# A change to a kernel

A Trainium2 kernel in raw Bass. Each change is traced through the code before it is run; then its result is given, and at the end why.

## The inputs

The reference program's inputs, by name, type and shape:

~~~text
x: float32 [8, 112, 256]
ctx_1024: float32 [8, 375, 256]
mask_1xSxS2_ik0: int32 [1, 112, 375]
mask_BxSxS2_ik1: int32 [8, 112, 375]
g_xattn: float32 [4]
g_ffn: float32 [4]
L0_xattn_qkv_w: float32 [768, 256]
L0_xattn_qkv_b: float32 [768]
L0_xattn_sa_out_w: float32 [256, 256]
L0_xattn_sa_out_b: float32 [256]
L0_xattn_in_proj_w: float32 [768, 256]
L0_xattn_in_proj_b: float32 [768]
L0_xattn_mha_out_w: float32 [256, 256]
L0_xattn_mha_out_b: float32 [256]
L0_xattn_lin1_w: float32 [1024, 256]
L0_xattn_lin1_b: float32 [1024]
L0_xattn_lin2_w: float32 [256, 1024]
L0_xattn_lin2_b: float32 [256]
L0_xattn_ln1_g: float32 [256]
L0_xattn_ln1_b: float32 [256]
L0_xattn_ln2_g: float32 [256]
L0_xattn_ln2_b: float32 [256]
L0_xattn_ln3_g: float32 [256]
L0_xattn_ln3_b: float32 [256]
L0_ffn_W_r: float32 [256, 256]
L0_ffn_W_k: float32 [256, 256]
L0_ffn_W_v: float32 [256, 256]
L0_ffn_mu_r: float32 [256]
L0_ffn_mu_k: float32 [256]
L1_xattn_Wq: float32 [256, 128]
L1_xattn_bq: float32 [128]
L1_xattn_Wk: float32 [256, 128]
L1_xattn_bk: float32 [128]
L1_xattn_Wv: float32 [256, 128]
L1_xattn_bv: float32 [128]
L1_xattn_Wo: float32 [128, 256]
L1_xattn_bo: float32 [256]
L1_ffn_gate_w: float32 [16, 256]
L1_ffn_Wg: float32 [16, 512, 256]
L1_ffn_Wu: float32 [16, 512, 256]
L1_ffn_Wd: float32 [16, 256, 512]
L1_ffn_Ws_g: float32 [512, 256]
L1_ffn_Ws_u: float32 [512, 256]
L1_ffn_Ws_d: float32 [256, 512]
L2_xattn_Wq: float32 [256, 256]
L2_xattn_bq: float32 [256]
L2_xattn_Wk: float32 [256, 256]
L2_xattn_bk: float32 [256]
L2_xattn_Wv: float32 [256, 256]
L2_xattn_bv: float32 [256]
L2_xattn_Wo: float32 [256, 256]
L2_xattn_bo: float32 [256]
L2_ffn_ln1_w: float32 [2, 256]
L2_ffn_ln1_b: float32 [2, 256]
L2_ffn_ln2_w: float32 [2, 256]
L2_ffn_ln2_b: float32 [2, 256]
L2_ffn_wq: float32 [2, 256, 256]
L2_ffn_wk: float32 [2, 256, 256]
L2_ffn_wv: float32 [2, 256, 256]
L2_ffn_wo: float32 [2, 256, 256]
L2_ffn_bq: float32 [2, 256]
L2_ffn_bk: float32 [2, 256]
L2_ffn_bv: float32 [2, 256]
L2_ffn_bo: float32 [2, 256]
L2_ffn_gate_w: float32 [2, 256, 8]
L2_ffn_gate_b: float32 [2, 8]
L2_ffn_e_w1: float32 [2, 8, 256, 1024]
L2_ffn_e_b1: float32 [2, 8, 1024]
L2_ffn_e_w2: float32 [2, 8, 1024, 256]
L2_ffn_e_b2: float32 [2, 8, 256]
L3_xattn_w_q: float32 [256, 1024]
L3_xattn_w_k: float32 [256, 1024]
L3_xattn_w_v: float32 [256, 1024]
L3_xattn_w_o: float32 [1024, 256]
L3_ffn_w_gate: float32 [1024, 256]
L3_ffn_w_up: float32 [1024, 256]
L3_ffn_w_down: float32 [256, 1024]
~~~

## The kernel

This version passes the check below. Parts that the changes do not touch are left out, as marked.

~~~python
from contextlib import ExitStack
import numpy as np
import concourse.bass as bass
from concourse import mybir
F32 = mybir.dt.float32
BF16 = mybir.dt.bfloat16
I32 = mybir.dt.int32
U32 = mybir.dt.uint32
ALU = mybir.AluOpType
ACT = mybir.ActivationFunctionType
AX_X = mybir.AxisListType.X
B, T, C = 8, 112, 256
S2 = 375
P = 128
# ... lines 15 to 27 left out
MAX_OF = -(-B * T // P)
TOK_SLOTS = 4
MAX_CHUNKS = (B * T * TOP2 + E2 * (P - 1)) // P
MIN_TURNS = -(-B * T * TOP2 // (P * TOK_SLOTS))
MAX_TURNS = -(-MAX_CHUNKS // TOK_SLOTS)
# ... lines 33 to 35 left out
ROWS = ["sa_b", "ln1_g", "ln1_b", "l0_bv", "l0_bo", "ln2_g", "ln2_b", "lin2_b", "ln3_g", "ln3_b",
# ... lines 37 to 44 left out
    def at(self, it, r=0, j=0):
# ... lines 46 to 60 left out
class Attention:
    def __init__(self, tiles, heads, d, keys, key_tiles, wq, wk, wv, bq=None, bk=None, bv=None,
# ... lines 63 to 70 left out
        self.steps = heads // self.group
        self.stay = 2 if self.paired and not self.whole_pairs else 1
        self.wq, self.wk, self.wv, self.bq, self.bk, self.bv = wq, wk, wv, bq, bk, bv
        self.mask, self.guard, self.scale = mask, guard, float(d) ** -0.5
# ... lines 75 to 77 left out
    def rows(self, s, j):
# ... lines 79 to 85 left out
def flamingo(nc, A, out):
    ctx = ExitStack()
    with ctx:
# ... lines 89 to 106 left out
        rows = sb("rows", [P, len(ROWS), C])
# ... lines 108 to 133 left out
        ids = sb("seq_experts", [T, B, TOP2], I32)
        b1q = sb("moe_b1", [P, SEQ_SLOTS, FF // P])
        tok_slot = sb("token_slots", [T, PAIRS], U32)
        tok_ids = sb("chunk_experts", [1, MAX_TURNS * TOK_SLOTS + 1], I32)
        tok_base = sb("chunk_rows", [1, MAX_TURNS * TOK_SLOTS + 4], I32)
# ... lines 139 to 147 left out
        LB = 4864
        arena = sb("arena", [P, LANES * LB])
# ... lines 150 to 184 left out
        off = {}
        for j in range(LANES):
# ... lines 187 to 190 left out
            off["n"] = at["n"] - 256 - j * LB
            E_odd.append(arena[:, j * LB + off["n"] + T:j * LB + off["n"] + T + S2])
            y.append(cut(arena, 256)[0:T, :])
            xT.append(three(cut(arena, 2 * T), 2))
            off["q"] = at["n"] - j * LB
# ... lines 196 to 198 left out
            off["e"] = at["n"] - j * LB
            E.append(cut(arena, 4 * T))
            off["p"] = at["n"] - j * LB
            PT.append(cut(arena, 4 * T))
            ga.append(arena[0:T, j * LB + off["e"]:j * LB + off["e"] + 512])
            off["s"] = at["n"] - j * LB
            spread.append(cut(arena, P)[0:T, :])
            at["n"] += at["n"] % 2
            off["c"] = at["n"] - j * LB
            cT.append(three(cut(arena, 2 * S2), 2))
            off["w"] = at["n"] - j * LB
            wide.append(cut(arena, 1024))
            accs.append(three(arena[0:T, j * LB + off["w"] + 256:j * LB + off["w"] + 256 + 2 * C], 2))
            assert at["n"] <= (j + 1) * LB, at["n"] - j * LB
        assert 2 * 2 * 4 * T <= off["e"] * 1
# ... lines 214 to 216 left out
        PT_all = lanes[:, :, off["p"]:off["p"] + 4 * T]
        PT_odd = [lanes[:, :, off["w"] + 2 * T:off["w"] + 5 * T],
                  stream[:, 24 * P:24 * P + LANES * 3 * T].rearrange("p (j w) -> p j w", j=LANES)]
        inv_all, OT_all = lanes[:, :, off["n"]:off["n"] + T], lanes[:, :, off["w"]:off["w"] + 8 * T]
# ... lines 221 to 234 left out
        n += LANES * FF
        x_rows = [[stream[0:T, n + j * 2 * C:n + j * 2 * C + C] for j in range(LANES)], xn]
        x_steps = [[stream[0:T, n + j * 2 * C + C:n + (j + 1) * 2 * C] for j in range(LANES)], y]
        assert n + LANES * 2 * C <= 8192
        assert off["w"] + 1024 + 20 * LANES <= LB
        tinies = [tiny, three(arena[0:T, off["w"] + 1024:off["w"] + 1024 + 20 * LANES], 20)]
        gate_bank, up_bank = [bank[0], bank[5], bank[2]], [bank[1], bank[6], bank[3]]
        x_turn_bank, turn_banks = [bank_bf[3], bank_bf[4]], [[bank_bf[4], bank_bf[4]], [bank_bf[4], bank_bf[3]]]
        down_banks = [[bank[7], bank[7]], [bank[7], bank[6]]]
        proj3_bank = [bank[7], bank[0], bank[2], bank[3]]
        gate_rows = [[arena[0:E2, j * LB + at_:j * LB + at_ + T] for j in range(LANES)]
                     for at_ in (off["s"], off["c"] + 520)]
        gate_rows_all = [lanes[0:E2, :, at_:at_ + T] for at_ in (off["s"], off["c"] + 520)]
        acc_pairs = [[lanes[0:T, 2 * h:2 * h + 2, off["w"] + 256 + it * C:off["w"] + 256 + (it + 1) * C]
                      for h in range(2)] for it in range(ITERS)]
        h2w = [three(arena[:, j * LB + off["c"]:j * LB + off["c"] + 2 * KC * T], 2) for j in range(LANES)]
        n = off["c"] + 72
        hrow = [three(arena[0:T, j * LB + n:j * LB + n + 2 * C], 2) for j in range(LANES)]
        n += 2 * C
        picks = arena[0:T, n:n + P].rearrange("t (g e) -> t g e", e=E2)
        picks_of = arena[0:T, n:n + P].rearrange("t (b k e) -> t b k e", k=TOP2, e=E2)
        before = arena[0:T, LB + n:LB + n + T]
        steps = arena[0:1, LB + n + T:LB + n + T + 30]
        groups_before = arena[:, 2 * LB + n:2 * LB + n + P]
        n += 3 * LB
        chunks_before = arena[0:E2, n:n + P]
        chunks_upto, whole = arena[0:E2, n + P:n + P + E2], arena[0:E2, n + P + E2:n + P + E2 + MAX_OF]
        of_expert = arena[:, n + P + 15:n + P + 15 + E2]
        assert n + P + 15 + E2 <= 3 * LB + off["w"]
        count = arena[:, 2048:2048 + T]
        place = arena[0:T, LB + 2048:LB + 2048 + P].rearrange("t (g e) -> t g e", e=E2)
        placef = arena[0:T, 2 * LB + 2048:2 * LB + 2048 + PAIRS]
# ... lines 267 to 272 stand in the diff
        SPARE = E2 * MAX_OF
        tok_hid = [arena[:, s * LB + 2048:s * LB + 2048 + 8 * P] for s in range(2)]
        tok_x = [arena[:, (2 + s) * LB + 2048:(2 + s) * LB + 2048 + C] for s in range(2)]
        tok_xT = [three(arena[:, (2 + s) * LB + 2048 + C:(2 + s) * LB + 2048 + 2 * C], 2) for s in range(2)]
        tok_y = [arena[:, (2 + s % 2) * LB + 2048 + (2 + s // 2) * C:(2 + s % 2) * LB + 2048 + (3 + s // 2) * C]
                 for s in range(TOK_SLOTS)]
        tok_got = stream[0:T, 4096:8192].rearrange("t (i j k c) -> t i j k c", i=ITERS, j=LANES, k=TOP2)
        def col(name, i=0, n=1):
            at_ = 0
            for k, v in COLS.items():
                if k == name:
                    return cols[:, at_ + i:at_ + i + n]
                at_ += v
        def row(name, n=T):
            return rows[0:n, ROWS.index(name), :]
        def row2(l, name, n=T):
            return rows[0:n, l * len(ROWS2) + ROWS2.index(name), :]
        NORM_A, NORM_B, NORM_A2, NORM_B2 = range(4)
        def f_norms(l):
            return (0, 2, 4, 5) if l == 0 else (0, 1, 2, 3)
        def norm_counts(n, of_x=1):
            m = n - of_x
            return dict(stats_done=m, var_ready=m, veps_ready=2 * m, rstd_ready=2 * m, normed=n)
        def attn_counts(a):
            m, g = a.tiles, a.tiles * a.steps
            return dict(kq_out=m, v_out=m, k_ready=0 if a.whole_pairs else m, q_ready=m, v_ready=m, scores=g,
                        v_split=m if a.paired else 0, rowmin_ready=g, probs=g, probs_turned=g, probs_T=g, probs_rest_T=g, probs_used=g,
                        rinv_ready=m * (2 if a.guard else 1), rinv_spread=m, rinv_out=m, rinv_T=m, o_T=m)
        def twice(r, j):
            return E_odd[j] if r % 2 else E[j]
        def turned_wide(r):
            return PT_odd[0] if r % 2 else PT_all
# ... lines 305 to 308 left out
        def no_mask(j):
            return zero_col[0:T, :].broadcast_to([T, S2])
# ... lines 311 to 347 left out
        p_m.append(phase(MAX_TURNS, lanes=1, tok_turned=TOK_SLOTS, tok_xT=TOK_SLOTS, tok_h_out=2 * TOK_SLOTS,
                         tok_gelu=2 * TOK_SLOTS, tok_y_out=TOK_SLOTS, tok_y_kept=TOK_SLOTS))
# ... lines 350 to 372 left out
        s_tw = [make(f"token_moe_weights_loaded{s}") for s in range(TOK_SLOTS)]
        s_xr = [make(f"token_rows_loaded{s}") for s in range(2)]
        s_yst = [make(f"token_outputs_stored{s}") for s in range(2)]
        s_route, s_rmm, s_tokadd, s_scat, s_zero, s_rconst, s_tid, s_picks, s_wo0 = (make(n) for n in (
# ... lines 377 to 392 left out
        def x_means(v, u, group):
# ... lines 394 to 396 left out
            turn_of = bass.ds(group * LANES, LANES)
# ... lines 398 to 400 left out
        def x_rstds(g, u, group):
            turn_of = bass.ds(group * LANES, LANES)
            wait_first(g, s_xveps, u + 1)
            g.tensor_tensor(x_rstd[:, turn_of], x_veps[:, turn_of], minus_half[0:T, :], ALU.pow).then_inc(s_xrstd, 1)
        def x_norm(v, k, p, it, dst):
            wait_first(v, s_xrstd, it + (use[k] + 1))
            for j in range(LANES):
                b = it * LANES + j
                v.tensor_scalar(dst(j), x_at(it, j), x_mean[:, bass.ds(b, 1)], x_rstd[:, bass.ds(b, 1)],
# ... lines 410 to 412 left out
        def norm_stats(v, p, it, r, src, ready=None):
# ... lines 414 to 437 left out
        def turn(pe, p, it, r, rn, src, idle=0, free=None):
# ... lines 439 to 494 left out
        def attend_tensor(pe, a, p, it, rx, keys_of, keys_ready, onto=None, free=None, ahead=0, last_step=None):
            def keys_queries(m, j):
# ... lines 497 to 503 left out
                else:
                    pe.wait_ge(*p["rowmin_ready"].at(it, m * a.steps - 1, j))
# ... lines 506 to 520 left out
            def scores_of(r):
                m, s = r // a.steps, r % a.steps
                for j in range(LANES):
                    rows = a.rows(s, j)
# ... lines 525 to 530 left out
                    if a.whole_pairs:
                        lhs, rhs = qT[j][rows, 0, :], split[j][rows, :, :]
                    else:
                        lhs = split[j][rows, a.odd(s, 0), :] if a.paired else qT[j][rows, 0, :]
                        rhs = kT[j][rows, 0:a.keys]
                    pe.matmul(bank_s[j][0:T, 0:a.group * a.keys], lhs, rhs, start=True, stop=True)\
                        .then_inc(p["scores"].sem, 1)
            def turn_probs(r):
                m, s = r // a.steps, r % a.steps
# ... lines 540 to 553 left out
            def outputs_of(r):
                m, s = r // a.steps, r % a.steps
# ... lines 556 to 562 left out
                for first in range(0, LANES, a.strips):
                    for i in range(n):
                        for j in range(first, min(first + a.strips, LANES)):
                            t, rows = 0 if a.whole_pairs else i, a.rows(s, j)
                            if a.paired:
                                e, f = a.odd(s, i), t * P + rows.start
                                v = a.by_parity[j][0:a.key_w, e, f:f + a.strip]
                            else:
                                v = V[j][0:a.key_w, t, rows]
                            last = pe.matmul(outs[rows, j * T:(j + 1) * T], v, a.turned(r)[0:a.key_w, j, i * T:(i + 1) * T],
# ... lines 573 to 586 left out
            for m in range(a.tiles):
                for s in range(a.steps):
                    r = m * a.steps + s
                    if s >= 2:
                        outputs_of(r - 2)
                    if s + 1 < a.steps:
# ... lines 593 to 627 left out
        def attend_vector(v, a, p, it, between=None, ahead=0, last_step=None):
# ... lines 629 to 647 left out
            def keep_v(m, j):
# ... lines 649 to 653 left out
                else:
                    bv = a.bv[0:a.key_w, m * P:(m + 1) * P].unsqueeze(1).broadcast_to([a.key_w, a.key_tiles, P])
# ... lines 656 to 668 left out
            def keep_rest(r):
# ... lines 670 to 672 left out
                if a.whole_pairs:
                    if r % a.steps + 1 < a.steps and (between is None or r not in between):
# ... lines 675 to 681 left out
            def invert_sums(m):
                v.wait_ge(*p["probs"].at(it, (m + 1) * a.steps - 1, LANES - 1))
# ... lines 684 to 689 left out
            def scale_heads(m):
                v.wait_ge(*p["probs_used"].at(it, (m + 1) * a.steps - 1))
# ... lines 692 to 700 left out
            for m in range(a.tiles):
                for s in range(a.steps):
                    r = m * a.steps + s
                    if s:
                        keep_rest(r - 1)
                    if s + 1 < a.steps:
# ... lines 707 to 728 left out
        def attend_scalar(act, a, p, it, ahead=0, own=()):
# ... lines 730 to 739 left out
            def exps(r, j):
                act.wait_ge(*p["rowmin_ready"].at(it, r, j))
                for i in range(a.group):
                    ks, h, n = slice(i * a.keys, (i + 1) * a.keys), a.head(r % a.steps, j, i), r % 2 * 2 + i
# ... lines 744 to 747 left out
            def keep_probs(r):
                if a.whole_pairs and r % a.steps + 1 < a.steps and r not in own:
# ... lines 750 to 765 left out
            for m in range(a.tiles):
                for s in range(a.steps):
                    r = m * a.steps + s
# ... lines 769 to 785 left out
        def attend_gpsimd(g, a, p, it, between=None):
            for m in range(a.tiles):
                if a.paired:
                    for j in range(LANES):
                        g.wait_ge(*p["v_ready"].at(it, m, j))
                        n = a.key_tiles
                        g.tensor_tensor(a.by_parity[j][0:a.key_w, :, 0:n * P].rearrange("s e (k f) -> s e k f", k=n),
                                        V[j][0:a.key_w, 0:n, :].unsqueeze(1).broadcast_to([a.key_w, 2, n, P]),
                                        parity_row[0:a.key_w, :, :].unsqueeze(2).broadcast_to([a.key_w, 2, n, P]),
# ... lines 795 to 798 left out
                for j in range(LANES):
                    last = g.tensor_copy(three(spread[j], a.heads),
                                         rinv[:, j, 0:a.heads].unsqueeze(2).broadcast_to([T, a.heads, a.d]))
# ... lines 802 to 809 left out
        def project_out(pe, p, it, r, w, ready, onto=False, stop=True, lanes_of=range(LANES), to=bank_s):
# ... lines 811 to 813 left out
                for c in range(n):
                    last = pe.matmul(to[j][0:T, 0:C], OT[j][:, c, :], w[:, c, :], start=(c == 0 and not onto),
                                     stop=(stop and c == n - 1))
                last.then_inc(p["proj_out"].sem, 1)
        def x_at(it, j):
            return X[:, it * LANES + j, :]
        def add_gated(v, p, it, src, gate, ready):
            for j in range(LANES):
                v.wait_ge(*ready(j))
                v.scalar_tensor_tensor(x_at(it, j), src(j), gates[0:T, gate:gate + 1], x_at(it, j), ALU.mult,
                                       ALU.add).then_inc(p["x_added"].sem, 1)
        at["n"] = 0
        xnT_all = cut(arena, KC * B * T).rearrange("p (k b t) -> p k b t", k=KC, b=B)
        hbuf = [arena[:, at["n"] + h * 4 * T:at["n"] + (h + 1) * 4 * T] for h in range(2)]
        assert at["n"] + 8 * T <= off["c"]
        xn_all = cut(arena, B * C)[0:T, :].rearrange("t (b c) -> t b c", b=B)
        sel = cut(arena, CAP * P)[0:T, :].rearrange("t (c g) -> t c g", c=CAP)
        selw = cut(arena, CAP * P)[0:T, :].rearrange("t (g c) -> t g c", c=CAP)
        n = off["c"] + 2 * S2
        expert_rows = arena[0:T, n:n + 2 * B * C].rearrange("s (b h f) -> s b h f", b=B, h=2)
        at["n"] = n + 2 * B * C
        assert at["n"] <= LB + off["c"]
        taken = cut(arena, KC * E1 * B * CAP).rearrange("p (k e n) -> p k e n", k=KC, e=E1)
        eo = cut(arena, E1 * C)[0:T, :].rearrange("s (e c) -> s e c", e=E1)
        selT = cut(arena, B * 2 * T)[0:T, :].rearrange("s (b h t) -> s b h t", b=B, h=2)
        assert at["n"] <= 3 * LB + off["c"]
        score = cut(arena, B * E1)[0:T, :].rearrange("t (b e) -> t b e", b=B)
        scoreT, scoreT2 = cut(arena, T), cut(arena, T)
        top16, topi16, topf = cut(arena, 16), cut(arena, 16, U32), cut(arena, CAP)
        rsc = cut(arena, 4 * LANES)[0:T, :].rearrange("t (n j) -> t n j", n=4)
        assert at["n"] <= LANES * LB, at["n"]
# ... lines 845 to 852 stand in the diff
                    three(region[:, n + 2048:n + 3072], 4))
        def moe_slot(s):
            if s < 2:
                return (three(stream[:, s * 4096:s * 4096 + 2048], 2),
                        three(stream[:, s * 4096 + 2048:s * 4096 + 4096], 8))
            n = (s - 2) * 2 * LB
            return three(arena[:, n:n + 2048], 2), three(arena[:, n + LB:n + LB + 2048], 8)
        def seq_hid(s):
            return arena[:, s * LB + 2048:s * LB + 2048 + 8 * T]
        ctx_turn = {"l0": 0, "l1": 1, "l2": 2, "l3": 3}
        def ctx_ready(which):
            return lambda it, j: (s_ctx[j], it * 16 + (ctx_turn[which] * ITERS * 16 + 16))
        end = {k: (v.sem, v.base + n) for k, (v, n) in {
            "l0x": (p_l0x["x_added"], B), "l0f": (p_l0f["x_added"], B), "l1x": (p_l1x["x_added"], B),
            "sh": (p_sh["added"], B), "l2x": (p_l2x["x_added"], B), "l3x": (p_l3x["x_added"], B),
            "l3f": (p_l3f["x_added"], B), "f0": (p_f[0]["acc_ready"], B), "f1": (p_f[1]["acc_ready"], B),
            "m1": (p_m[1]["added"], ITERS * SEQ_ITEMS)}.items()}
        block = ctx.enter_context(nc.Block())
        @block.sync
        def _(sp):
            def load(dst, src, s):
                sp.dma_start(dst, src).then_inc(s, 16)
            def weight(dst, name, s):
                load(dst, A[name].rearrange("(k p) n -> p k n", p=P), s)
            def context(which, it, j, before=None):
                if before is not None:
                    sp.wait_ge(*before)
                load(cT[j], A["ctxT"][:, it * LANES + j, :].rearrange("(k p) s -> p k s", p=P), s_ctx[j])
            load(X[:, 0:LANES, :], A["x"][0:LANES].rearrange("b t c -> t b c"), s_x)
            load(ident[:, :], A["identity"], s_x)
            load(cols[:, :], A["columns"], s_x)
            load(gates[:, :], A["gates"].partition_broadcast(P), s_x)
            for dst, name in ((w_sv, "l0_wsv"), (w_so, "l0_wso")):
                weight(dst, name, s_wl0)
            load(rows[:, 0:7, :], A["rows"][0:7].partition_broadcast(P), s_wl0)
            load(X[:, LANES:, :], A["x"][LANES:].rearrange("b t c -> t b c"), s_raw3)
            for dst, name in ((w_q0, "l0_wq"), (w_k0, "l0_wk"), (w_v0, "l0_wv")):
                weight(dst, name, s_wl3)
            for j in range(LANES):
                context("l0", 0, j)
            load(rows[:, 7:, :], A["rows"][7:].partition_broadcast(P), s_const)
            load(causal[:, :], A["causal"], s_const)
            load(iota[:, :], A["iota"], s_const)
            load(iota8[:, :], A["iota8"].partition_broadcast(T), s_const)
            load(gate_b[:, :, :], A["moe_gate_b"].partition_broadcast(T), s_const)
            for dst, name in ((w_o0, "l0_wo"), (w_l1, "l0_w1"), (w_l2, "l0_w2"), (w_r, "l0_wr"),
                              (w_k, "l0_wkk"), (w_v, "l0_wvv"), (w_q1, "l1_wq"), (w_k1, "l1_wk"),
                              (w_v1, "l1_wv"), (w_o1, "l1_wo")):
                weight(dst, name, s_wo0)
            for dst, name in ((w_sg, "ws_g"), (w_su, "ws_u"), (w_sd, "ws_d"), (w_gate1, "l1_gate"),
                              (w_q2, "l2_wq"), (w_k2, "l2_wk"), (w_v2, "l2_wv"), (w_o2, "l2_wo"),
# ... lines 904 to 911 stand in the diff
                load(wg, A["e_wg"][e].rearrange("(k p) n -> p k n", p=P), s_ew[s])
                load(wu, A["e_wu"][e].rearrange("(k p) n -> p k n", p=P), s_ew[s])
                load(wd, A["e_wd"][e].rearrange("(k p) n -> p k n", p=P), s_ew[s])
            for s in range(2):
                expert(s, s)
            for j in range(LANES):
                context("l0", 1, j, p_l0x["v_out"].at(0, a0.tiles - 1, j))
            sp.wait_ge(*end["l0x"])
            load(maskb[0].bitcast(I32), A["mask1"][0], s_const)
            for j in range(LANES):
                context("l1", 0, j, p_l0x["v_out"].at(1, a0.tiles - 1, j))
            for j in range(LANES):
                context("l1", 1, j, p_l1x["v_out"].at(0, a1.tiles - 1, j))
            sp.wait_ge(*end["l1x"])
            load(rows[:, 0:2 * len(ROWS2), :], A["rows2"].partition_broadcast(P), s_rows2)
            for e in range(2, EX_SLOTS):
                expert(e, e)
            def rows_of_turn(i):
                sp.wait_ge(s_stored, 16 * EX_SLOTS * (i + 1))
                for e in range(i * EX_SLOTS, (i + 1) * EX_SLOTS):
                    h, n = e // HALF_E, e % HALF_E
                    load(expert_rows[n * CAP:(n + 1) * CAP, :, h, :], scratch[e].rearrange("b c f -> c b f"), s_rows_in)
            sp.wait_ge(s_selTk, B)
            for i in range(1, E1 // EX_SLOTS):
                for s in range(EX_SLOTS):
                    sp.wait_ge(*p_ex["e_out"].at(i - 1, 0, s))
                    expert(i * EX_SLOTS + s, s)
            for i in range(E1 // EX_SLOTS):
                rows_of_turn(i)
            for j in range(LANES):
                context("l2", 0, j)
            def chosen(l, s, sem, e):
                w1, w2 = moe_slot(s)
                load(w1, A["moe_w1"][l, bass.ds(e, 1)].rearrange("o (k p) n -> p (o k) n", p=P), sem)
                load(w2, A["moe_w2"][l, bass.ds(e, 1)].rearrange("o (k p) n -> p (o k) n", p=P), sem)
                load(b1q[:, s, :], A["moe_b1"][:, l, bass.ds(e * E2, E2)], sem)
            sp.wait_ge(*end["sh"])
            for it in range(ITERS):
                for j in range(LANES):
                    if it:
# ... lines 952 to 958 stand in the diff
            load(raw3[1], A["raw_u"], s_raw3)
            for dst, name in ((w_q3, "l3_wq"), (w_k3, "l3_wk"), (w_v3, "l3_wv"), (w_o3, "l3_wo")):
                weight(dst, name, s_wl3)
            for dst, name in ((w_f[1][0], "f1_wq"), (w_f[1][1], "f1_wk"), (w_f[1][2], "f1_wv"),
                              (w_f[1][3], "f1_wo"), (w_f[1][4], "f1_gate")):
                weight(dst, name, s_wf1)
            for dst, name in ((before, "before"), (steps, "steps"), (groups_before, "groups_before"),
                              (chunks_before, "chunks_before"), (chunks_upto, "chunks_upto"), (whole, "whole"),
                              (of_expert, "of_expert")):
                load(dst, A[name], s_rconst)
            def chunk_expert(it, r):
                e = sp.value_load(tok_ids[0:1, bass.ds(it * TOK_SLOTS + r, 1)], min_val=0, max_val=E2 - 1)
                chosen(0, r, s_tw[r], e)
            sp.wait_ge(s_tid, 2)
            turns = sp.value_load(tok_ids[0:1, MAX_TURNS * TOK_SLOTS:MAX_TURNS * TOK_SLOTS + 1], min_val=MIN_TURNS,
                                  max_val=MAX_TURNS)
            chunk_expert(0, 0)
            chunk_expert(0, 1)
            sp.wait_ge(s_scat, 16 * PAIRS)
            for r in range(2, TOK_SLOTS):
                if r == 2:
                    sp.wait_ge(*end["f0"])
                chunk_expert(0, r)
            with sp.Fori(1, turns) as it:
                for r in range(TOK_SLOTS):
                    sp.wait_ge(*p_m[0]["tok_y_out"].at(it - 1, r))
                    chunk_expert(it, r)
            load(raw3[2], A["raw_d"], s_raw3)
            def seq_expert(it, r):
                e = sp.value_load(ids[0:1, bass.ds(it * LANES + r // TOP2, 1), r % TOP2], min_val=0, max_val=E2 - 1)
                chosen(1, r % SEQ_SLOTS, s_qw[r % SEQ_SLOTS], e)
# ... lines 990 to 1006 left out
            for it in range(ITERS):
                for j in range(LANES):
                    sp.wait_ge(*p_l3f["x_added"].at(it, 0, j))
                    b = it * LANES + j
                    load(out[b], X[:, b, :], s_out)
            sp.wait_ge(s_out, 16 * B)
        @block.gpsimd
        def _(g):
# ... lines 1015 to 1045 left out
                    g.tensor_tensor(xa[j], xn[j], row("ln2_g"), ALU.mult).then_inc(p["residual"].sem, 1)
                for j in range(LANES):
                    g.wait_ge(*p["residual"].at(it, 0, j))
                    g.tensor_tensor(xa[j], xa[j], made[:, 2, :], ALU.add).then_inc(p["residual"].sem, 1)
                norm_rstd(g, p, it, 2)
            chain(p_l0f, 0, name="l0f")
            chain(p_l1x, 0, a1, name="l1x")
            x_rstds(g, use["rt"] + 1, 1)
            x_rstds(g, use["l2x"], 0)
            g.wait_ge(s_set, 4)
            def rstds_twice(group):
                of, n = slice(group * LANES, (group + 1) * LANES), 4 + 5 * group
                a, b = tiny[:, 15, :], tiny[:, 18, :]
                g.wait_ge(s_xrstd, use["f0"] + group + 1)
                g.tensor_tensor(a, x_rstd[:, of], x_rstd[:, of], ALU.mult).then_inc(s_half, 1)
                g.wait_ge(s_half, n + 1)
                g.tensor_tensor(b, a, x_mv[:, :, 1], ALU.mult).then_inc(s_half, 1)
                g.wait_ge(s_half, n + 2)
                g.tensor_scalar(a, b, EPS, None, ALU.add).then_inc(s_half, 1)
                g.wait_ge(s_half, n + 3)
                g.tensor_tensor(b, a, minus_half[0:T, :], ALU.pow).then_inc(s_half, 1)
                g.wait_ge(s_half, n + 4)
                g.tensor_tensor(tiny[:, 16 + group, :], b, x_rstd[:, of], ALU.mult).then_inc(s_half, 1)
            p = p_l2x
            x_rstds(g, use["l2x"] + 1, 1)
            attend_gpsimd(g, a2, p, 0)
            x_rstds(g, use["l2x"] + 2, 0)
            rstds_twice(0)
            attend_gpsimd(g, a2, p, 1)
            x_rstds(g, use["f0"] + 1, 1)
            rstds_twice(1)
            p = p_f[0]
# ... lines 1078 to 1084 stand in the diff
                for j in range(LANES):
                    for k in range(TOP2):
# ... lines 1087 to 1093 stand in the diff
                return g.value_load(tok_base[0:1, bass.ds(it * TOK_SLOTS + r, 1)], min_val=0, max_val=SPARE * P)
            def chunk_rows(at_, r):
# ... lines 1096 to 1102 stand in the diff
                chunk_rows(begin[r], r)
            for r in range(2):
                at_ = rows_at(0, r + 2)
                wait_first(g, *p_m[0]["tok_turned"].at(0, r))
                chunk_rows(at_, r)
            with g.Fori(0, turns) as it:
                for r in range(TOK_SLOTS):
# ... lines 1110 to 1116 stand in the diff
            def gather(i):
# ... lines 1118 to 1124 stand in the diff
                for j in range(LANES):
                    g.wait_ge(s_yg[j], TOP2 * 16)
                gather(1)
            p = p_f[1]
            gather(0)
            norm_rstd(g, p, 0, NORM_A)
            attend_gpsimd(g, af[1], p, 0, {0: gather_rest, 1: lambda: norm_rstd(g, p, 0, NORM_B)})
            norm_rstd(g, p, 0, NORM_A2)
            attend_gpsimd(g, af[1], p, 1)
            norm_rstd(g, p, 0, NORM_B2)
            g.wait_ge(s_wmean, 2)
            g.wait_ge(*p_f[1]["g_out"].at(ITERS - 1, 0, LANES - 1))
            for i in range(3):
                g.tensor_scalar(raw3[i], raw3[i], wabs[:, 2, i:i + 1], ROUND, ALU.mult, ALU.add).then_inc(s_tern, 1)
            for i in range(3):
                g.wait_ge(s_tern, i + 1)
                g.tensor_scalar(raw3[i], raw3[i], -ROUND, 1.0, ALU.add, ALU.min).then_inc(s_tern, 1)
            for i in range(3):
                g.wait_ge(s_tern, 3 + i + 1)
                if i == 2:
                    g.wait_ge(s_tern, 7)
                g.tensor_scalar(tern[i], raw3[i], -1.0, None, ALU.max).then_inc(s_tern, 1)
            x_rstds(g, use["l3x"], 0)
            chain(p_l3x, 0, a3, name="l3x")
            x_rstds(g, use["l3f"] + 1, 1)
        @block.scalar
        def _(act):
            act.wait_ge(s_x, 16 * 4)
            act.activation(gates[:, :], gates[:, :], ACT.Tanh).then_inc(s_folded, 1)
            act.wait_ge(s_fold, 1)
            act.copy(sv_T, three(bank[1], 4)).then_inc(s_folded, 1)
# ... lines 1156 to 1159 left out
            act.copy(rows[0:T, 0, :], bank[3][0:T, 0:C]).then_inc(s_folded, 1)
# ... lines 1161 to 1179 left out
            for it in range(ITERS):
                p = p_l0f
                for h in range(2):
                    act.wait_ge(*p["turned"].at(it, 0, 2 * h + 1))
                    for i in range(4):
                        last = act.activation(pair_of(h, off["e"] + i * T + 1, T - 1),
# ... lines 1186 to 1267 left out
            for l in range(2):
                p = p_f[l]
                first2 = f_norms(l)[NORM_A2]
                for it in range(ITERS):
# ... lines 1272 to 1275 left out
                    if l == 0 and it:
                        act.wait_ge(s_rmm, 1)
                        act.copy(count[0:P // 2, :], bank[4][0:P // 2, 0:T]).then_inc(s_route, 1)
# ... lines 1279 to 1294 left out
                act.copy(count, bank[0][:, 0:T]).then_inc(s_route, 1)
# ... lines 1296 to 1298 left out
                act.wait_ge(s_tid, 2)
                turns = act.value_load(tok_ids[0:1, MAX_TURNS * TOK_SLOTS:MAX_TURNS * TOK_SLOTS + 1], min_val=MIN_TURNS,
                                       max_val=MAX_TURNS)
                with act.Fori(0, turns) as it:
                    for r in range(TOK_SLOTS):
# ... lines 1304 to 1342 left out
        def _(pe):
            pe.wait_ge(s_x, 16 * 4)
            pe.wait_ge(s_set, 1)
            for e in range(2):
                last = pe.matmul(bank[0][:, e * P:(e + 1) * P], parity[:, e:e + 1].broadcast_to([P, P]), ident[:, :],
# ... lines 1348 to 1365 left out
            for m in range(KC):
                last = pe.matmul(bank[3][0:T, 0:C], col("l0_sv", m).broadcast_to([P, T]), w_so[:, m, :], start=False,
                                 stop=(m == KC - 1))
            last.then_inc(s_fold, 1)
            def turn_rows_of(dst, names):
                for n, i in enumerate(names):
                    for c in range(KC):
                        k = n * KC + c
                        last = pe.matmul(dst[:, k:k + 1], rows[0:1, i, c * P:(c + 1) * P], one_col[0:1, 0:1], start=True,
# ... lines 1375 to 1465 left out
            for c in range(CAP):
                last = pe.matmul(bank[4 + c // 4][0:T, c % 4 * P:(c % 4 + 1) * P],
                                 topf[:, c:c + 1].broadcast_to([P, T]), ident[:, :], start=True, stop=True)
# ... lines 1469 to 1537 left out
            def add_gate_bias(p, l, it):
# ... lines 1539 to 1552 left out
                for j in range(LANES):
                    pe.matmul(bank[7 - j // 2][0:T, j % 2 * C:(j % 2 + 1) * C], gate_rows[l][j], rows[0:E2, 12 + l, :],
# ... lines 1555 to 1591 left out
            def slots_of(i, to):
# ... lines 1593 to 1596 left out
                pe.matmul(to[0:T, 0:P // 2], whole_of.broadcast_to([E2, T]), chunks_before[:, of], start=False,
                          stop=True).then_inc(s_rmm, 1)
            for l in range(2):
# ... lines 1600 to 1602 left out
                for it in range(ITERS):
# ... lines 1604 to 1610 left out
                    if l == 0 and it:
                        pe.wait_ge(s_picks, TOP2)
                        pe.matmul(bank[4][0:P // 2, 0:T], picked[:, 0:P // 2], one_col[0:T, 0:1].broadcast_to([T, T]),
                                  start=True, stop=True).then_inc(s_rmm, 1)
                        pe.wait_ge(s_rconst, 16 * 7)
                        pe.wait_ge(s_route, 2)
                        slots_of(0, bank[5])
                    if l == 1:
                        turn_second(it)
                        pe.wait_ge(*p["hmean_ready"].at(it))
                        for j in range(LANES):
                            last = matmuls(pe, bank[7][0:T, 256 + j * E2:256 + (j + 1) * E2],
                                           [(hmean[:, 1, j, c:c + 1].broadcast_to([P, T]), w_f[1][4][:, c, :])
# ... lines 1624 to 1646 left out
                pe.matmul(bank[0][:, 0:T], picked, one_col[0:T, 0:1].broadcast_to([T, T]), start=True,
                          stop=True).then_inc(s_rmm, 1)
                pe.wait_ge(s_route, 6)
                slots_of(1, bank[2])
                pe.matmul(bank[1][0:E2, 0:T], of_expert, count, start=True, stop=True).then_inc(s_rmm, 1)
                pe.wait_ge(s_route, 11)
                pe.matmul(bank[3][0:T, 0:E2], used.broadcast_to([E2, T]), chunks_upto, start=True, stop=True)
                pe.matmul(bank[3][0:T, E2:2 * E2], used.broadcast_to([E2, T]), ident[0:E2, 0:E2], start=True,
# ... lines 1655 to 1657 left out
                def turn_rows(it, r):
                    pe.wait_ge(s_xr[r % 2], it * (8 * TOK_SLOTS) + (r // 2 + 1) * 16)
# ... lines 1660 to 1683 left out
                pe.wait_ge(s_tid, 2)
                turns = pe.value_load(tok_ids[0:1, MAX_TURNS * TOK_SLOTS:MAX_TURNS * TOK_SLOTS + 1], min_val=MIN_TURNS,
                                      max_val=MAX_TURNS)
# ... lines 1687 to 1691 left out
                with pe.Fori(0, turns) as it:
                    chunk_hidden(it, 0)
                    for r in range(TOK_SLOTS):
                        if r + 1 < TOK_SLOTS:
# ... lines 1696 to 1700 left out
                pe.matmul(bank[5][:, 0:3], one_col[:, 0:1].broadcast_to([P, P]), wabs[:, 0, :], start=True,
# ... lines 1702 to 1789 left out
        def _(v):
# ... lines 1791 to 1804 left out
            def mix_rows(it, h):
                v.wait_ge(*p_l0f["mixed_prev"].at(it, h))
                for i in range(4):
                    last = v.scalar_tensor_tensor(
                        pair_of(h, (off["q"] if i < 2 else off["p"]) + i % 2 * T, T),
                        psum[:, 4 + 2 * h:6 + 2 * h, i % 2 * T:(i % 2 + 1) * T], col("mu_r", i),
                        pair_of(h, off["e"] + i * T, T), ALU.mult, ALU.add)
                last.then_inc(p_l0f["mixed"].sem, 1)
            for it in range(ITERS):
# ... lines 1814 to 1822 left out
                for j in range(LANES):
                    if j == 2 and it == ITERS - 1:
                        v.memset(lanes[:, :, off["e"]:off["e"] + 4 * T].rearrange("p j (i t) -> p j i t", t=T)[:, :, :, 0:1],
# ... lines 1826 to 1889 left out
            v.tensor_scalar(maskb[0], maskb[0].bitcast(I32), 0.0, BIG, ALU.is_equal, ALU.mult).then_inc(s_set, 1)
# ... lines 1891 to 1936 left out
            v.tensor_tensor(selw.rearrange("t g c -> t c g"), sel, score.rearrange("t b e -> t (b e)").unsqueeze(1).broadcast_to([T, CAP, P]),
# ... lines 1938 to 1965 left out
            for it in range(ITERS):
# ... lines 1967 to 1970 left out
                for j in range(LANES):
                    v.wait_ge(s_maskl[j], it * 16 + 16)
                    v.tensor_scalar(maskb[j], maskb[j].bitcast(I32), 0.0, BIG, ALU.is_equal, ALU.mult)\
# ... lines 1974 to 1980 left out
            def gates_first(p, l, it):
                if l == 1:
                    v.wait_ge(*p["g_out"].at(it, 0, LANES - 1))
                    v.tensor_tensor(gsm[:, 0, :, :], three(bank[7][0:T, 256:256 + LANES * E2], LANES),
                                    gate_b[:, 1, :].unsqueeze(1).broadcast_to([T, LANES, E2]), ALU.add)\
# ... lines 1986 to 2003 left out
            def gates_second(p, l, it):
                of = slice(it * LANES, (it + 1) * LANES)
                v.wait_ge(*p["g_topf"].at(it))
                for k in range(TOP2):
                    chosen_k = picks_of[:, of, k, :] if l == 0 else gsm[:, 2 + k, :, :]
                    last = v.tensor_tensor(chosen_k, iota8[:, :].unsqueeze(1).broadcast_to([T, LANES, E2]),
                                           gsm[:, 5, :, k:k + 1].broadcast_to([T, LANES, E2]), ALU.is_equal)
# ... lines 2011 to 2022 left out
                for k in range(TOP2):
                    chosen_k = picks_of[:, of, k, :] if l == 0 else gsm[:, 2 + k, :, :]
                    v.tensor_tensor(gsm[:, 2 + k, :, :], chosen_k,
                                    tiny[:, 3 + k, :].unsqueeze(2).broadcast_to([T, LANES, E2]), ALU.mult)\
# ... lines 2027 to 2032 left out
            def add_tokens(it, j):
                v.wait_ge(s_yg[j], TOP2 * (it + 1) * 16)
                for k in range(TOP2):
                    if k:
                        v.wait_ge(s_tokadd, it * SEQ_ITEMS + TOP2 * j + 1)
                    v.scalar_tensor_tensor(accs[j][:, it, :], tok_got[:, it, j, k, :], cw[:, it * LANES + j, k:k + 1],
# ... lines 2039 to 2058 left out
            def slots_of(i, src, products, done):
                of, half = slice(i * SEQ_ITEMS, (i + 1) * SEQ_ITEMS), P // 2
                v.wait_ge(s_rmm, products)
                v.tensor_tensor(place[:, of, :], src[0:T, 0:half].rearrange("t (g e) -> t g e", e=E2), picks[:, of, :],
                                ALU.mult).then_inc(s_route, 1)
                v.wait_ge(s_route, done + 1)
                v.tensor_reduce(placef[:, of], place[:, of, :], AX_X, ALU.add).then_inc(s_route, 1)
                v.wait_ge(s_route, done + 2)
                v.tensor_copy(tok_slot[:, of], placef[:, of]).then_inc(s_route, 1)
# ... lines 2068 to 2097 left out
            for l in range(2):
# ... lines 2099 to 2118 left out
                if l == 0:
                    v.memset(whole_of, float(MAX_OF)).then_inc(s_route, 1)
# ... lines 2121 to 2128 left out
                            if it and r == 0:
                                x_norm(v, "l3x", p_l3x, 0, acc(0))
                        add_l2_ffn(it)
                        if it == 0:
                            x_stats(v, use["l3x"], 0, lambda j: (s_gadd, j + 1))
                    continue
                slots_of(1, bank[2], 4, 6)
                v.wait_ge(s_rmm, 5)
                v.tensor_scalar(fill, whole, bank[1][0:E2, 0:1], None, ALU.is_lt).then_inc(s_route, 1)
                v.wait_ge(s_route, 10)
                v.tensor_reduce(used, fill, AX_X, ALU.add).then_inc(s_route, 1)
                v.wait_ge(s_rmm, 6)
                n = MAX_TURNS * TOK_SLOTS
                v.tensor_tensor(held[:, 0:n, :], bank[3][0:1, 0:E2].unsqueeze(1).broadcast_to([1, n, E2]),
                                steps[:, 0:n].unsqueeze(2).broadcast_to([1, n, E2]), ALU.is_le).then_inc(s_route, 1)
                v.tensor_scalar(held[:, n:n + 1, 0:MAX_TURNS].rearrange("o c e -> o (c e)"), steps[:, n:n + MAX_TURNS],
                                bank[3][0:1, E2 - 1:E2], None, ALU.is_lt).then_inc(s_route, 1)
                v.tensor_scalar(chunks_left, bank[3][0:1, E2:2 * E2], -1.0, float(MAX_OF), ALU.mult, ALU.add)\
                    .then_inc(s_route, 1)
                v.wait_ge(s_route, 13)
                v.tensor_reduce(idf[:, 0:n], held[:, 0:n, :], AX_X, ALU.add)
                v.tensor_reduce(idf[:, n:n + 1], held[:, n, 0:MAX_TURNS], AX_X, ALU.add).then_inc(s_tid, 1)
                v.wait_ge(s_tid, 1)
                v.tensor_scalar(tok_ids[:, :], idf[:, 0:n + 1], float(E2 - 1), None, ALU.min).then_inc(s_tid, 1)
                v.wait_ge(s_route, 14)
                v.tensor_tensor(held[:, 0:n, :], held[:, 0:n, :], chunks_left.unsqueeze(1).broadcast_to([1, n, E2]),
                                ALU.mult).then_inc(s_route, 1)
                v.wait_ge(s_route, 15)
                v.tensor_reduce(basef[:, 0:n], held[:, 0:n, :], AX_X, ALU.add).then_inc(s_route, 1)
                v.wait_ge(s_route, 16)
                v.tensor_tensor(basef[:, 0:n], basef[:, 0:n], steps[:, 0:n], ALU.add).then_inc(s_route, 1)
# ... lines 2160 to 2165 stand in the diff
                p = p_m[0]
                def keep_rows(it, r):
                    v.wait_ge(*p["tok_turned"].at(it, r))
                    if r >= 2:
                        v.wait_ge(*p["tok_h_out"].at(it, 2 * (r - 2) + 1))
                    for c in range(KC):
                        last = v.tensor_scalar(tok_xT[r % 2][:, c, :], bank[6 + r % 2][:, c * P:(c + 1) * P],
                                               normf[:, 2, c:c + 1], normf[:, 3, c:c + 1], ALU.mult, ALU.add)
                    last.then_inc(p["tok_xT"].sem, 1)
                keep_rows(0, 0)
                keep_rows(0, 1)
                with v.Fori(0, turns) as it:
                    for r in range(TOK_SLOTS):
                        keep_rows(it, r + 2)
                        v.wait_ge(*p["tok_y_out"].at(it, r))
                        if r >= 2:
                            v.wait_ge(s_yst[r % 2], it * (8 * TOK_SLOTS) + r // 2 * 16)
                        v.tensor_copy(tok_y[r], bank[4 + r % 2][:, 0:C]).then_inc(p["tok_y_kept"].sem, 1)
                v.wait_ge(s_raw3, 64)
                for i in range(3):
                    v.tensor_reduce(wabs[:, 0, i:i + 1], raw3[i], AX_X, ALU.add, apply_absolute_value=True)\
                        .then_inc(s_abs, 1)
                v.wait_ge(s_wsum, 2)
                v.tensor_scalar(wabs[:, 1, :], bank[5][:, 0:3], 1.0 / (C * FF), EPS, ALU.mult, ALU.max).then_inc(s_wmean, 1)
                v.wait_ge(s_wmean, 1)
                v.reciprocal(wabs[:, 2, :], wabs[:, 1, :]).then_inc(s_wmean, 1)
                v.tensor_tensor(ffn_out_scale[:, :], wabs[:, 1, 2:3], gates[:, 7:8], ALU.mult).then_inc(s_wmean, 1)
                v.tensor_tensor(cube_scale[:, 0:1], wabs[:, 1, 0:1], wabs[:, 1, 0:1], ALU.mult).then_inc(s_wmean, 1)
                v.wait_ge(s_wmean, 4)
                v.scalar_tensor_tensor(cube_scale[:, 1:2], cube_scale[:, 0:1], 1.0 / 127.0 ** 3, wabs[:, 1, 1:2],
                                       ALU.mult, ALU.mult).then_inc(s_wmean, 1)
# ... lines 2197 to 2345 left out
def _lay_out(i):
# ... lines 2347 to 2356 left out
    a["steps"] = np.concatenate([np.arange(MAX_TURNS * TOK_SLOTS), np.arange(MAX_TURNS) * TOK_SLOTS])\
# ... lines 2358 to 2365 left out
    a["zeros"] = np.zeros((P, C), np.float32)
# ... lines 2367 to 2408 left out
    a["rows"] = np.stack([r[n] for n in ROWS])
    a["rows2"] = np.stack([f("L2_ffn_" + n)[l] for l in range(2) for n in ROWS2])
    return a
def kernel(**inputs):
# ... lines 2413 to 2416 left out
    for name, a in _lay_out(inputs).items():
        a = np.ascontiguousarray(a)
        arrays["in_" + name] = a
        aps[name] = nc.dram_tensor("in_" + name, a.shape, mybir.dt.from_np(a.dtype), kind="ExternalInput").ap()
    out = nc.dram_tensor("out_x", (B, T, C), F32, kind="ExternalOutput").ap()
    flamingo(nc, aps, out)
    return run_bass_kernel_spmd(nc, [arrays], core_ids=[0]).results[0]["out_x"]
~~~

## The check

Each version is built for the chip and then run in the instruction-level simulator with its race detector on. The run must end, and the outputs must be finite and agree with the reference within bounds. A version can fail by a data race, a semaphore race, a deadlock, NaN or inf, wrong values, a read of memory that it has not written, or a refusal by the build. The simulator fills memory that was never written with NaN and refuses most reads of bytes that still belong to an earlier tile.

## Change 1, to the kernel above

~~~diff
--- before.py
+++ after.py
@@ -267,6 +267,7 @@
         fill, used = arena[0:E2, 3 * LB + 2048:3 * LB + 2048 + MAX_OF], arena[0:E2, 3 * LB + 2060:3 * LB + 2061]
         held = arena[0:1, 3 * LB + 2100:3 * LB + 2100 + 240].rearrange("o (c e) -> o c e", e=E2)
         idf = arena[0:1, 3 * LB + 2400:3 * LB + 2430]
+        tok_put = arena[0:1, LB + off["w"] + 1024:LB + off["w"] + 1024 + MAX_TURNS * TOK_SLOTS].bitcast(I32)
         whole_of = arena[0:E2, 3 * LB + 2062:3 * LB + 2063]
         chunks_left = arena[0:1, 3 * LB + 2064:3 * LB + 2064 + E2]
         basef = arena[0:1, 3 * LB + 2432:3 * LB + 2462]
@@ -845,8 +846,7 @@
         at["n"] = 6144
         rxT = [three(cut(stream, KC * T), KC) for _ in range(LANES)]
         scratch = nc.dram_tensor("expert_out", (E1, B, CAP, C), F32, kind="Internal").ap()
-        tok_rows = nc.dram_tensor("token_rows", ((SPARE + 1) * P, C), F32, kind="Internal").ap()
-        tok_outs = nc.dram_tensor("token_outputs", ((SPARE + 1) * P, C), F32, kind="Internal").ap()
+        tok_rows = nc.dram_tensor("token_rows", ((SPARE + 2) * P, C), F32, kind="Internal").ap()
         def expert_slot(s):
             n, region = s % 2 * 3072, stream if s < 2 else region0
             return (three(region[:, n:n + 1024], 2), three(region[:, n + 1024:n + 2048], 2),
@@ -904,8 +904,8 @@
                               (w_f[0][0], "f0_wq"), (w_f[0][1], "f0_wk"), (w_f[0][2], "f0_wv"),
                               (w_f[0][3], "f0_wo"), (w_f[0][4], "f0_gate")):
                 weight(dst, name, s_wl1)
-            def clear(rows):
-                load(rows.rearrange("(c p) f -> c p f", p=P), A["zeros"].unsqueeze(0).broadcast_to([SPARE + 1, P, C]),
+            def clear_rows():
+                load(tok_rows.rearrange("(c p) f -> c p f", p=P), A["zeros"].unsqueeze(0).broadcast_to([SPARE + 2, P, C]),
                      s_zero)
             def expert(e, s):
                 wg, wu, wd = expert_slot(s)
@@ -952,7 +952,8 @@
                         context("l2", it, j, p_l2x["v_out"].at(0, a2.tiles - 1, j))
                         sp.wait_ge(*p_l2x["rowmin_ready"].at(0, a2.tiles * a2.steps - 1, j))
                     load(maskb[j].bitcast(I32), A["mask2"][it * LANES + j], s_maskl[j])
-                clear((tok_rows, tok_outs)[it])
+                if it:
+                    clear_rows()
             sp.wait_ge(*end["l2x"])
             load(rows[0:E2, 12:14, :], A["moe_b2"], s_rows2)
             load(raw3[0], A["raw_g"], s_raw3)
@@ -1078,7 +1079,7 @@
             for it in range(ITERS):
                 attend_gpsimd(g, af[0], p, it)
                 norm_rstd(g, p, 0, it)
-            g.wait_ge(s_zero, 32)
+            g.wait_ge(s_zero, 16)
             for i in range(ITERS):
                 g.wait_ge(s_route, 5 if i == 0 else 9)
                 g.wait_ge(*p["normed"].at(0, f_norms(0)[NORM_A2 + i], LANES - 1))
@@ -1087,7 +1088,7 @@
                         n = (i * LANES + j) * TOP2 + k
                         g.indirect_dma_start(tok_rows, bass.IndirectOffsetOnAxis(ap=tok_slot[:, n:n + 1], axis=0),
                                              hrow[j][:, i, :], None).then_inc(s_scat, 16)
-            g.wait_ge(s_tid, 3)
+            g.wait_ge(s_tid, 4)
             turns = g.value_load(tok_ids[0:1, MAX_TURNS * TOK_SLOTS:MAX_TURNS * TOK_SLOTS + 1], min_val=MIN_TURNS,
                                  max_val=MAX_TURNS)
             def rows_at(it, r):
@@ -1096,7 +1097,7 @@
                 g.dma_start(tok_x[r % 2], tok_rows[bass.ds(at_, P), :]).then_inc(s_xr[r % 2], 16)
             def keep_outputs(it, n, at_):
                 wait_first(g, *p_m[0]["tok_y_kept"].at(it, n))
-                g.dma_start(tok_outs[bass.ds(at_, P), :], tok_y[n]).then_inc(s_yst[n % 2], 16)
+                g.dma_start(tok_rows[bass.ds(at_, P), :], tok_y[n]).then_inc(s_yst[n % 2], 16)
             begin = [rows_at(0, r) for r in range(2)]
             g.wait_ge(s_scat, 16 * PAIRS)
             for r in range(2):
@@ -1110,7 +1111,8 @@
                     at_ = rows_at(it, r + 4)
                     wait_first(g, *p_m[0]["tok_turned"].at(it, r + 2))
                     chunk_rows(at_, r)
-                    keep_outputs(it, r, rows_at(it, r))
+                    keep_outputs(it, r, g.value_load(tok_put[0:1, bass.ds(it * TOK_SLOTS + r, 1)], min_val=0,
+                                                     max_val=(SPARE + 1) * P))
             for s in range(2):
                 wait_first(g, s_xr[s], turns * (8 * TOK_SLOTS) + 32)
                 wait_first(g, s_yst[s], turns * (8 * TOK_SLOTS))
@@ -1118,7 +1120,7 @@
                 for j in range(LANES):
                     for k in range(TOP2):
                         n = (i * LANES + j) * TOP2 + k
-                        g.indirect_dma_start(tok_got[:, i, j, k, :], None, tok_outs,
+                        g.indirect_dma_start(tok_got[:, i, j, k, :], None, tok_rows,
                                              bass.IndirectOffsetOnAxis(ap=tok_slot[:, n:n + 1], axis=0))\
                             .then_inc(s_yg[j], 16)
             def gather_rest():
@@ -2160,6 +2162,12 @@
                 v.wait_ge(s_route, 17)
                 v.tensor_scalar(tok_base[:, n:n + 4], steps[:, 0:4], 0.0, float(SPARE * P), ALU.mult, ALU.add)
                 v.tensor_scalar(tok_base[:, 0:n], basef[:, 0:n], float(SPARE), float(P), ALU.min, ALU.mult)\
+                    .then_inc(s_tid, 1)
+                v.tensor_scalar(steps[:, 0:n], basef[:, 0:n], float(SPARE), None, ALU.is_ge).then_inc(s_route, 1)
+                v.wait_ge(s_route, 18)
+                v.tensor_tensor(basef[:, 0:n], basef[:, 0:n], steps[:, 0:n], ALU.add).then_inc(s_route, 1)
+                v.wait_ge(s_route, 19)
+                v.tensor_scalar(tok_put[:, 0:n], basef[:, 0:n], float(SPARE + 1), float(P), ALU.min, ALU.mult)\
                     .then_inc(s_tid, 1)
                 v.wait_ge(s_tid, 2)
                 turns = v.value_load(tok_ids[0:1, n:n + 1], min_val=MIN_TURNS, max_val=MAX_TURNS)
~~~

### Trace

1. The diff, hunk by hunk.
 - Views: `tok_put`, 24 int32 columns on partition 0 in the tail of lane 1 of `arena`.
 - DRAM: `tok_rows` grows to `(SPARE + 2) * P` rows, and `tok_outs` goes.
 - sync: `clear(rows)` becomes `clear_rows()`, 58 blocks, semaphore `s_zero`.
 - sync: the clear is issued only at `it` = 1.
 - gpsimd: `s_zero` wait 32 to 16; `s_tid` wait 3 to 4; outputs stored into `tok_rows`; store address from `tok_put`; gather from `tok_rows`.
 - vector: three added instructions on `steps`, `basef` and `tok_put`, `s_route` up to 19, `s_tid` up to 4.

2. Constants. B*T = 896, so `MAX_OF` = 7. A lane set of four gives ITERS = 2. With E2 = 8 and TOP2 = 2, `MAX_CHUNKS` = (1792 + 1016) // 128 = 21, `MAX_TURNS` = 6, `MIN_TURNS` = 4, n = 24 and `SPARE` = 56. E2 and TOP2 stand in left-out lines; the values fit `held` (240 = 30 × 8) and `idf` of 30 columns. `tok_rows` then has blocks 0 to 57.

3. Does `tok_put` lie on live bytes? It spans lane 1, `off["w"] + 1024` to `+ 1048`. `wide` ends at `off["w"] + 1024`, and `assert off["w"] + 1024 + 20 * LANES <= LB` leaves at least 80 columns. `tinies[1]` uses that tail in lane 0 only. From `2 * 2 * 4 * T <= off["e"]`, off e is at least 1792; adding E 448, PT 448, spread 128 and cT 750 puts off w at 3566 or more, so the tail begins at 4590 or later. `tok_hid` in lane 1 ends at 3072, and `moe_slot` ends at 2048. `before` and `steps` sit at off c + 584 to off c + 726, below off w = off c + 750. `held`, `idf`, `basef` are in lane 3. The earlier expert phase may cover the tail through `taken`, but waits such as `end["sh"]` and `end["l2x"]` stand between. No printed line touches the tail while `tok_put` is live; views on left-out lines cannot be checked.

4. Is `s_route` exact? Printed increments: `whole_of` 1, `count` half 2 (`pe.wait_ge(s_route, 2)`), `slots_of(0)` 3 to 5 (gpsimd waits 5), `count` 6, `slots_of(1, bank[2], 4, 6)` 7 to 9, `fill` 10, `used` 11, two `held` writes 12 and 13, `chunks_left` 14, product 15, reduce 16, add 17. The added `is_ge` makes 18 and the add 19. The waits for 18 and 19 each have one producer, the instruction just before on the same queue. No wait is ambiguous.

5. Is `s_tid` exact? `idf` gives 1, `tok_ids` 2, `tok_base` 3, `tok_put` 4. All come from vector in order. sync, scalar, tensor and vector still wait for 2, which means `tok_ids` as before. gpsimd waits for 4, so both tables are written before its first `value_load`.

6. Neighbouring vector instructions. `tok_base[:, n:n + 4]` reads `steps[:, 0:4]`, then `tok_base[:, 0:n]` reads `basef`, then the new `is_ge` writes `steps` with no wait between. Is that write early? Only a write after a read is involved; the Trainium skill states that VectorE's queue is strict FIFO, and the stale hazard it measures is read after write. One instruction stands between, and the destination write comes after the pipeline. Each true read-after-write, `steps` into the add and `basef` into `tok_put`, has `v.wait_ge(s_route, 18)` and `19`. The add rewrites `basef` after the `is_ge`, which followed the `tok_base` read and has completed. `steps` and `basef` have no later printed reader of the old values.

7. Operands: all are on partition 0 in SBUF, fp32 in, and for `tok_put` int32 out through a bitcast of a 4-byte view. The largest value, 57 × 128 = 7296, is exact. Start quadrants agree.

8. Values. For a step s below the total U, the sum of `chunks_left` over finished experts plus s gives 7e + local, at most 55; the flag is 0 and put equals base. For s = U, all eight terms count: 56 − U + U = 56, flag 1, 57, put = 57 × 128. For s = 23 and U = 18: 61, flag 1, 62, minimum 57. So spare reads use block 56 and spare writes block 57. `max_val=(SPARE + 1) * P` with P rows ends at 7424, the tensor's last row.

9. The loop, with reads and writes now in one tensor. Trip it = 0, r = 0: `chunk_rows` reads chunk 4, then `keep_outputs` writes chunk 0. Is the read of chunk 0 finished? `turn_rows` waits `s_xr[0] >= 16`; `tok_turned`, `tok_xT`, `tok_y_out` and `tok_y_kept` follow, and `wait_first` on `tok_y_kept` precedes the store. Middle trip it = 2, r = 1: reads chunk 13, writes chunk 9, whose `s_xr[1]` value is 64 + 16. Reads 10 to 13 may be in flight, each in another block.

10. Last trip, turns = 5, U = 18: prefetches 20 to 23 read block 56, stores 18 and 19 go to block 57. No store meets a spare read. With turns = 6, indices 24 to 27 read the four columns set to `SPARE * P`, and put indices stop at 23.

11. Stores 18 and 19 both target block 57 under `s_yst[0]` and `s_yst[1]`, unordered with each other. The Trainium skill says DMAs through the same engine are not ordered. Are those bytes ever read? `tok_slot` names only real slots below 56 × 128, so values cannot suffer. As to the detector, the old stores had this very pattern: base 56 for both into `tok_outs`, from the same `tok_y` tiles and semaphores. The change moves the block without making a new overlap.

12. Clear and scatter. One clear adds 16 to `s_zero`, and `g.wait_ge(s_zero, 16)` now means its full completion, with nothing else printed incrementing it. Scatters follow that wait; loads and stores follow `g.wait_ge(s_scat, 16 * PAIRS)`. Padding rows and block 56 therefore hold zeros.

13. Gather. Before it, `s_yst[s]` must reach `turns * 32`: two stores of 16 per turn on each semaphore, so all stores have landed. Every routed slot lies in a chunk below U, and turns × 4 covers U, so each row read holds an output, not the scattered input. Removing the `tok_outs` clear leaves no unwritten row read.

14. Weighing. The riskiest new access is the store into `tok_rows` beside prefetches of the same tensor; the `tok_y_kept` wait after `s_xr`, together with block 57 for spares, closes it. Remaining doubt is the unseen use of lane 1's tail and the overlap of spare stores. The forecast is a pass.

Verdict before the run: it passes the check (chance of passing: 86 in 100).

### Result

The version failed with a data race.

~~~text
RaceCondition: Single-core race (core 0)
WRITE(arena) without proper synchronization with prior op READ(arena) which is DVE instruction #1451, but this WRITE is only synchronized with DVE instructions through #1450.
Prior Instruction I-15788 : DVE TensorScalarPtr wait:S[routing_step]>=17 out=[dt.int32@chunk_rows_set+24:[[28, 1], [1, 4]]] in=[dt.float32@arena_set+8560:[[19456, 1], [1, 4]], 0, 7168] op0=AluOpType.mult reverse0=False op1=AluOpType.add reverse1=False apply_transpose=False is_tensor_scalar_addr=False is_scalar_tensor_tensor=False is_tensor_tensor_scan=False negate_second_output=False 
Current Instruction I-15790 : DVE TensorScalarPtr out=[dt.float32@arena_set+8560:[[19456, 1], [1, 24]]] in=[dt.float32@arena_set+17024:[[19456, 1], [1, 24]], 56] op0=AluOpType.is_ge reverse0=False op1=AluOpType.bypass reverse1=False apply_transpose=False is_tensor_scalar_addr=False is_scalar_tensor_tensor=False is_tensor_tensor_scan=False negate_second_output=False  update:S[routing_step]++1
~~~

## Trying a fix

The message names a WRITE of `arena_set+8560`, 24 columns, by the added `is_ge` (I-15790), against a READ of the first four of those columns by I-15788. That read is `tok_base[:, n:n + 4]`, built from `steps[:, 0:4]`, DVE instruction #1451. The wait for `routing_step` at 17 orders the write only through #1450, the add on `basef`. Both later reads are issued without a wait before the new line overwrites `steps`; queue order does not prove that #1451 has finished. A repair that keeps the write to `steps` has to supply its completion. The next instruction, the `tok_base[:, 0:n]` write, already raises `s_tid` to 3 and follows #1451 on the queue, so a wait for 3 before `is_ge` covers both without a new increment. The other added writes already stand behind `s_route` 18 and 19.

~~~diff
--- before.py
+++ after.py
@@ -2164,4 +2164,5 @@
                 v.tensor_scalar(tok_base[:, 0:n], basef[:, 0:n], float(SPARE), float(P), ALU.min, ALU.mult)\
                     .then_inc(s_tid, 1)
+                v.wait_ge(s_tid, 3)
                 v.tensor_scalar(steps[:, 0:n], basef[:, 0:n], float(SPARE), None, ALU.is_ge).then_inc(s_route, 1)
                 v.wait_ge(s_route, 18)
~~~

The third `s_tid` increment is issued before the new wait and the fourth after it, so the wait is satisfiable and exact. The pair on `idf`, ordered by `s_tid` 1 alone, shows that a later increment covers the instruction before it. No count changes. What remains is whatever the first race hid: loads and stores sharing `tok_rows`, the spare stores in block 57, and unseen users of lane 1's tail. The traced waits make a pass likely. Chance of passing: 86 in 100.

The patched version passed the check.

The pass confirms that `v.wait_ge(s_tid, 3)` orders the overwrite, and the check found no second fault; the patched version was not run on a chip. The patch cures the fault and keeps the whole change. It gives up any overlap of `is_ge` with the two `tok_base` writes, the second of which does not touch `steps`. An increment on the first alone would be narrower, but would shift the later counts.

## Why change 1 failed

The rule comes from the check: on one VectorE queue, a write over bytes that an earlier compute instruction reads needs a wait covering that read or an explicit drain; issue order does not count. Before the change no printed line wrote `steps` after the `steps[:, 0:4]` read, so none was needed.

Harm on a chip is unclear. The Trainium skill gives VectorE a strict FIFO and measures a stale read-after-write, which does not settle write-after-read.

The trace in hindsight. Step 6 went wrong. It had the exact pair, "the new `is_ge` writes `steps` with no wait between", and closed it with "Only a write after a read is involved". It took FIFO issue order and one intervening instruction as completion, and argued from a measurement of read-after-write alone. Its remark that the destination write "comes after the pipeline" describes a single instruction; the check does not count it as ordering against an earlier instruction's read.

The printed code showed the pattern. The two reduces read `held`, the second increments `s_tid`, and `v.wait_ge(s_tid, 1)` stands before `held` is overwritten in place. The patched version orders the `steps` overwrite in the same way.

Step 9's "Reads 10 to 13 may be in flight" is too wide: `tok_x` has two buffers, and the `tok_turned` wait before the read of chunk 13 means that reads 10 and 11 have landed. That slip is harmless. The final counts, `s_route` 19 and `s_tid` 4, are right. The message puts `steps` at 8560, which gives `off["c"]` = 3000 and `off["w"]` = 3750, inside step 3's bound. The pattern of step 11's overlapping spare stores remains in the patched version.

To carry over. When an added VectorE instruction reuses a buffer as scratch, find every earlier reader of those bytes, on its own queue as well as on the others, and a wait that covers its completion. In this check, FIFO order does not clear a write-after-read between two VectorE compute instructions.
